# Macaron block: gated feed-forward, attention across head channels, gated feed-forward

A Trainium2 kernel in Tile, and a series of changes to it. Each change is traced through the code, then its result is given.

The kernel walks 32 tiles of 128 tokens through three phases, with layer norm on the vector and scalar engines and most transposes and the matrix products on the tensor engine. Two of the three column parts of most feed-forward products go through a seven-product Winograd scheme over tile pairs; the third part also carries the 64 centroid columns, whose softmax fills `qsel` and `best`. The cluster mask needs every tile, so unmasked products are parked in DRAM (`d1`, `d2`) and masked in the next phase, except for six tiles kept in SBUF at the end. Full-width activations rotate through 26 slots of the tag `row`, while `stage`, `attn` and `late` are opened one after another beside the lasting pools `const`, `data` and `small`. Tiles of one tag are first written in the order of the code, and semaphores generated from tile dependencies order the engines and DMAs.

## The reference

~~~python
import numpy as np
import jax
import jax.numpy as jnp
def _softmax(x, axis=-1):
    return jax.nn.softmax(x, axis=axis)
def _gelu(x):
    return jax.nn.gelu(x, approximate=True)
def _silu(x):
    return jax.nn.silu(x)
def _sigmoid(x):
    return jax.nn.sigmoid(x)
def _layernorm(x, axis=-1, eps=1e-05):
    m = jnp.mean(x, axis=axis, keepdims=True)
    v = jnp.var(x, axis=axis, keepdims=True)
    return (x - m) / jnp.sqrt(v + eps)
def _scatter_add(tgt, idx, src, axis=0):
    return tgt.at[idx].add(src)
def _segment_sum(src, seg, n):
    return jax.ops.segment_sum(src, seg, n)
kernel_name = 'mk_macaron_d1_jaxref_r4_1d75a3'
def setup_inputs(seed: int=0):
    np.random.seed(seed)
    _w = jnp.asarray
    def _L0_attn_setup():
        import jax, jax.numpy as jnp
        import numpy as np
        EMB = 1024
        HEADS = 32
        SCALE = 4
        D = EMB // HEADS
        HKV = HEADS // SCALE
        B, S = (2, 512)
        key = jax.random.key(seed)
        ks = jax.random.split(key, 7)
        std = 0.02
        return {'x': jax.random.normal(ks[0], (B, S, EMB), jnp.float32), 'Wq': jax.random.normal(ks[1], (EMB, D, HEADS), jnp.float32) * std, 'bq': jnp.zeros((D, HEADS), jnp.float32), 'Wk': jax.random.normal(ks[2], (EMB, D, HKV), jnp.float32) * std, 'bk': jnp.zeros((D, HKV), jnp.float32), 'Wv': jax.random.normal(ks[3], (EMB, D, HKV), jnp.float32) * std, 'bv': jnp.zeros((D, HKV), jnp.float32)}
    _L0_attn_in = _L0_attn_setup()
    def _L0_ffn_setup():
        import jax, jax.numpy as jnp
        import numpy as np
        IN_F = 1024
        OUT_F = 1024
        N_CLUSTERS = 64
        THRESHOLD = 0.01
        TEMPERATURE = 0.1
        BATCH, SEQ = (4, 512)
        key = jax.random.key(seed)
        k1, k2, k3, k4, k5 = jax.random.split(key, 5)
        s = 1.0 / np.sqrt(IN_F)
        return {'input': jax.random.normal(k1, (BATCH, SEQ, IN_F), dtype=jnp.float32), 'weight': jax.random.normal(k2, (OUT_F, IN_F), dtype=jnp.float32) * s, 'bias': jax.random.uniform(k3, (OUT_F,), dtype=jnp.float32, minval=-s, maxval=s), 'centroids': jax.random.normal(k4, (N_CLUSTERS, IN_F), dtype=jnp.float32) * s, 'assignments': jax.random.randint(k5, (OUT_F,), 0, N_CLUSTERS, dtype=jnp.int32)}
    _L0_ffn_in = _L0_ffn_setup()
    _d = {'L0_attn_x': _L0_attn_in['x'], 'L0_attn_Wq': _L0_attn_in['Wq'], 'L0_attn_bq': _L0_attn_in['bq'], 'L0_attn_Wk': _L0_attn_in['Wk'], 'L0_attn_bk': _L0_attn_in['bk'], 'L0_attn_Wv': _L0_attn_in['Wv'], 'L0_attn_bv': _L0_attn_in['bv'], 'L0_ffn_weight': _L0_ffn_in['weight'], 'L0_ffn_bias': _L0_ffn_in['bias'], 'L0_ffn_centroids': _L0_ffn_in['centroids'], 'L0_ffn_assignments': _L0_ffn_in['assignments']}
    _x0 = _d['L0_attn_x']
    _d['L0_attn_x'] = jax.random.normal(jax.random.fold_in(jax.random.key(seed), 1), (4, 1024, 1024), dtype=_x0.dtype)
    del _x0
    return _d
def reference(L0_attn_x, L0_attn_Wq, L0_attn_bq, L0_attn_Wk, L0_attn_bk, L0_attn_Wv, L0_attn_bv, L0_ffn_weight, L0_ffn_bias, L0_ffn_centroids, L0_ffn_assignments):
    def _L0_attn_ref(x, Wq, bq, Wk, bk, Wv, bv):
        import jax, jax.numpy as jnp
        import numpy as np
        EMB = 1024
        HEADS = 32
        SCALE = 4
        D = EMB // HEADS
        HKV = HEADS // SCALE
        B, S = (2, 512)
        q = jnp.einsum('bse,edh->bsdh', x, Wq) + bq
        k = jnp.einsum('bse,edh->bsdh', x, Wk) + bk
        v = jnp.einsum('bse,edh->bsdh', x, Wv) + bv
        k = jnp.repeat(k, SCALE, axis=-1)
        v = jnp.repeat(v, SCALE, axis=-1)
        scores = jnp.einsum('bsdh,bseh->bsde', q, k) / np.float32(np.sqrt(D))
        attn = jax.nn.softmax(scores, axis=-1)
        out = jnp.einsum('bsde,bseh->bsdh', attn, v)
        return out.reshape(x.shape[:-1] + (EMB,))
    def _L0_ffn_ref(input, weight, bias, centroids, assignments):
        import jax, jax.numpy as jnp
        import numpy as np
        IN_F = 1024
        OUT_F = 1024
        N_CLUSTERS = 64
        THRESHOLD = 0.01
        TEMPERATURE = 0.1
        BATCH, SEQ = (4, 512)
        shape = input.shape
        x = input.reshape(-1, shape[-1])
        dots = jax.nn.softmax(x @ centroids.T / TEMPERATURE, axis=-1)
        hits = dots > THRESHOLD
        query_sel = jnp.any(hits, axis=1)
        cluster_sel = jnp.any(hits, axis=0)
        row_sel = cluster_sel[assignments]
        dense = x @ weight.T + bias
        out = jnp.where(query_sel[:, None] & row_sel[None, :], dense, jnp.zeros((), dense.dtype))
        return out.reshape(*shape[:-1], -1)
    x = L0_attn_x
    x = x + 0.5 * _L0_ffn_ref(_layernorm(x, axis=-1), L0_ffn_weight, L0_ffn_bias, L0_ffn_centroids, L0_ffn_assignments)
    x = x + _L0_attn_ref(_layernorm(x, axis=-1), L0_attn_Wq, L0_attn_bq, L0_attn_Wk, L0_attn_bk, L0_attn_Wv, L0_attn_bv)
    x = x + 0.5 * _L0_ffn_ref(_layernorm(x, axis=-1), L0_ffn_weight, L0_ffn_bias, L0_ffn_centroids, L0_ffn_assignments)
    return x
_drawn_inputs = setup_inputs
def setup_inputs(seed=0):
    import zlib
    import numpy as np
    out = dict(_drawn_inputs(seed))
    spreads = {'L0_attn_bq': (0.0, 0.8), 'L0_attn_bk': (0.0, 0.8), 'L0_attn_bv': (0.0, 0.577)}
    factors = {'L0_ffn_bias': 4.42}
    for name, (base, spread) in spreads.items():
        noise = np.random.default_rng([zlib.crc32(name.encode()), seed]).standard_normal(out[name].shape)
        drawn = base * np.exp(spread * noise) if base else spread * noise
        out[name] = jnp.asarray(drawn.astype(out[name].dtype))
    for name, factor in factors.items():
        out[name] = (out[name] * factor).astype(out[name].dtype)
    return out
~~~

## The kernel

This version passes the check below.

~~~python
import math
from contextlib import ExitStack
import concourse.bass as bass
import concourse.tile as tile
from concourse import mybir
from concourse.masks import make_identity
from concourse._compat import with_exitstack
F32 = mybir.dt.float32
I32 = mybir.dt.int32
AF = mybir.ActivationFunctionType
ALU = mybir.AluOpType
AX = mybir.AxisListType
P = 128
EMB = 1024
KT = EMB // P
D = 32
HEADS = 32
HKV = 8
REP = HEADS // HKV
NCL = 64
EPS = 1e-5
THRESHOLD = 0.01
INV_TEMP = 10.0
QK_SCALE = 1.0 / math.sqrt(D)
NQKV = 3 * D * HKV
QROW = P // 4
NBLK = P // 16
HALF = 368
PARTS = ((0, HALF), (HALF, 2 * HALF), (2 * HALF, EMB + NCL))
KEPT = 6
ROWS = 26
@with_exitstack
def kernel_body(
    ctx: ExitStack,
    tc: tile.TileContext,
    x: bass.AP,
    wq: bass.AP,
    bq: bass.AP,
    wk: bass.AP,
    bk: bass.AP,
    wv: bass.AP,
    bv: bass.AP,
    w: bass.AP,
    bias: bass.AP,
    cent: bass.AP,
    assign: bass.AP,
    out: bass.AP,
):
    nc = tc.nc
    xf = x.flatten_outer_dims()
    of = out.flatten_outer_dims()
    NT = xf.shape[0] // P
    FIRST_KEPT = NT - KEPT
    const = ctx.enter_context(tc.tile_pool(name="const", bufs=1))
    data = ctx.enter_context(tc.tile_pool(name="data", bufs=1))
    small = ctx.enter_context(tc.tile_pool(name="small", bufs=2))
    psum = ctx.enter_context(tc.tile_pool(name="psum", bufs=1, space=bass.MemoryType.PSUM))
    dram = ctx.enter_context(tc.tile_pool(name="dram", bufs=1, space=bass.MemoryType.DRAM))
    ident = const.tile([P, P], F32, name="ident")
    make_identity(nc, ident)
    ones = const.tile([NCL, P], F32, name="ones")
    nc.vector.memset(ones, 1.0)
    eps = const.tile([P, 1], F32, name="eps")
    nc.vector.memset(eps, EPS)
    cidx_i = const.tile([NCL, 1], I32, name="cidx_i")
    nc.gpsimd.iota(cidx_i, pattern=[[0, 1]], base=0, channel_multiplier=1)
    cidx = const.tile([NCL, 1], F32, name="cidx")
    nc.vector.tensor_copy(cidx, cidx_i)
    tq = const.tile([P, 16], F32, name="tq")
    nc.gpsimd.memset(tq, 1.0)
    for base, sign in ((0, 1), (HKV - 1, -1)):
        nc.gpsimd.affine_select(
            out=tq,
            in_=tq,
            pattern=[[-sign * HKV, 16]],
            compare_op=ALU.is_ge,
            fill=0.0,
            base=base,
            channel_multiplier=sign,
        )
    tmask = const.tile([P, 4], F32, name="tmask")
    nc.vector.tensor_reduce(tmask, tq.rearrange("p (i t) -> p t i", t=4), AX.X, ALU.add)
    wc = const.tile([P, KT, EMB + NCL], F32, name="wc")
    wqkv = const.tile([P, KT, NQKV], F32, name="wqkv")
    brow = const.tile([P, EMB], F32, name="brow")
    bqkv = const.tile([P, NQKV], F32, name="bqkv")
    qsel = [const.tile([P, NT], F32, name=f"qsel{i}") for i in range(2)]
    best = [const.tile([P, NCL], F32, name=f"best{i}") for i in range(2)]
    for b in best:
        nc.vector.memset(b, 0.0)
    ctx.enter_context(tc.manual_schedule())
    xt, dt_, xT = {}, {}, {}
    d1 = [dram.tile([P, EMB], F32, tag=f"d1_{t}", name=f"d1_{t}") for t in range(NT)]
    xTd = [dram.tile([P, EMB], F32, tag=f"xTd_{t}", name=f"xTd_{t}") for t in range(NT)]
    d2 = [dram.tile([P, EMB], F32, tag=f"d2_{t}", name=f"d2_{t}") for t in range(NT)]
    y2 = [dram.tile([P, EMB], F32, tag=f"y2_{t}", name=f"y2_{t}") for t in range(NT)]
    def rows(ap, t):
        return ap[t * P : (t + 1) * P, :]
    def row(name):
        return data.tile([P, EMB], F32, tag="row", bufs=ROWS, name=name)
    def load_x(t, src, which):
        xt[t] = row(f"x{which}_{t}")
        nc.sync.dma_start(out=xt[t], in_=src)
    def bank(name):
        return psum.tile([P, 512], F32, tag="mm", bufs=4, name=name)
    def moments(src, name):
        st = small.tile([P, 2, 6], F32, tag="bn", name=f"bn_{name}")
        for i in range(2):
            nc.vector.bn_stats(st[:, i, :], src[:, i * 512 : (i + 1) * 512])
        mv = small.tile([P, 2], F32, tag="mv", bufs=3, name=f"mv_{name}")
        nc.vector.bn_aggr(mv, st.rearrange("p a b -> p (a b)"))
        nc.scalar.activation(mv[:, 1:2], mv[:, 1:2], AF.Sqrt, bias=eps)
        return mv
    def normed(src, mv, name):
        sc = small.tile([P, 2], F32, tag="sc", bufs=3, name=f"sc_{name}")
        nc.vector.reciprocal(sc[:, 0:1], mv[:, 1:2])
        nc.vector.tensor_scalar(sc[:, 1:2], mv[:, 0:1], sc[:, 0:1], -1.0, ALU.mult, ALU.mult)
        xn = row(f"xn_{name}")
        nc.scalar.activation(xn, src, AF.Identity, bias=sc[:, 1:2], scale=sc[:, 0:1])
        return xn
    def transposed(xn, name):
        t_ = row(f"xT_{name}").rearrange("p (k c) -> p k c", c=P)
        for h in range(2):
            tp = bank(f"tp_{name}_{h}").rearrange("p (j c) -> p j c", j=4)
            for j in range(4):
                k = 4 * h + j
                nc.tensor.transpose(tp[:, j, :], xn[:, k * P : (k + 1) * P], ident)
            nc.scalar.copy(t_[:, 4 * h : 4 * h + 4, :], tp)
        return t_
    def product(src, wts, lo, hi, name):
        p = bank(name)[:, : hi - lo]
        for k in range(KT):
            nc.tensor.matmul(p, src[:, k, :], wts[:, k, lo:hi], start=(k == 0), stop=(k == KT - 1))
        return p
    def ffn_part(src, i, dst, name):
        lo, hi = PARTS[i]
        p = product(src, wc, lo, hi, f"ff_{name}_{i}")
        hi = min(hi, EMB)
        nc.vector.tensor_tensor(dst[:, lo:hi], p[:, : hi - lo], brow[:, lo:hi], ALU.add)
        return p[:, hi - lo : hi - lo + NCL] if i == 2 else None
    def rest(t):
        for i in range(2):
            ffn_part(xT[t], i, dt_[t], f"3_{t}")
        del xT[t]
    def weight_sums(pool, name):
        w11, w12 = wc[:, :4, :HALF], wc[:, :4, HALF : 2 * HALF]
        w21, w22 = wc[:, 4:, :HALF], wc[:, 4:, HALF : 2 * HALF]
        ts = [pool.tile([P, 4, HALF], F32, tag=f"ws{i}", name=f"ws{i}_{name}") for i in range(4)]
        t1, t2, t3, t4 = ts
        sub = ALU.subtract
        nc.gpsimd.tensor_tensor(t1, w12, w11, sub)
        nc.gpsimd.tensor_tensor(t2, w22, t1, sub)
        nc.gpsimd.tensor_tensor(t4, w21, t2, sub)
        nc.gpsimd.tensor_tensor(t3, w22, w12, sub)
        bstep = pool.tile([P, HALF], F32, tag="bstep", name=f"bstep_{name}")
        nc.gpsimd.tensor_tensor(bstep, brow[:, HALF : 2 * HALF], brow[:, :HALF], sub)
        return ts, bstep
    def token_sums(a, b, name):
        a11, a12, a21, a22 = xT[a][:, :4], xT[a][:, 4:], xT[b][:, :4], xT[b][:, 4:]
        ss = []
        for i in range(2):
            r = row(f"ts{i}_{name}_{a}").rearrange("p (h k c) -> p h k c", h=2, k=4)
            ss += [r[:, 0], r[:, 1]]
        s1, s2, s3, s4 = ss
        sub = ALU.subtract
        nc.gpsimd.tensor_tensor(s1, a21, a22, ALU.add)
        nc.gpsimd.tensor_tensor(s2, s1, a11, sub)
        nc.gpsimd.tensor_tensor(s3, a11, a21, sub)
        nc.gpsimd.tensor_tensor(s4, a12, s2, sub)
        return ss
    def winograd(a, b, ss, ts, pool, name):
        s1, s2, s3, s4 = ss
        (t1, t2, t3, t4), bstep = ts
        a11, a12, a22 = xT[a][:, :4], xT[a][:, 4:], xT[b][:, 4:]
        w11, w21, w22 = wc[:, :4, :HALF], wc[:, 4:, :HALF], wc[:, 4:, HALF : 2 * HALF]
        ca, cb = (dt_[t][:, : 2 * HALF].rearrange("p (h c) -> p h c", h=2) for t in (a, b))
        add = ALU.add
        def prod(i, src, wts, onto=None):
            ps = onto
            if onto is None:
                ps = pool.tile([P, 512], F32, tag="st", bufs=4, name=f"st{i}_{name}_{a}")[:, :HALF]
            for k in range(4):
                nc.tensor.matmul(
                    ps,
                    src[:, k, :],
                    wts[:, k, :],
                    start=(k == 0 and onto is None),
                    stop=(k == 3),
                    skip_group_check=onto is not None,
                )
            return ps
        p1 = prod(1, a11, w11)
        nc.vector.tensor_tensor(ca[:, 0], p1, brow[:, :HALF], add)
        yield
        p = prod(6, s2, t2)
        nc.vector.tensor_tensor(ca[:, 1], p, ca[:, 0], add)
        yield
        p = prod(7, s3, t3)
        nc.vector.tensor_tensor(cb[:, 0], p, ca[:, 1], add)
        nc.vector.tensor_tensor(cb[:, 1], cb[:, 0], bstep, add)
        nc.vector.tensor_tensor(ca[:, 1], ca[:, 1], bstep, add)
        yield
        p = prod(4, a22, t4)
        nc.vector.tensor_tensor(cb[:, 0], p, cb[:, 0], add)
        yield
        p5 = prod(5, s1, t1)
        nc.vector.tensor_tensor(cb[:, 1], p5, cb[:, 1], add)
        yield
        prod(2, a12, w21, onto=p1)
        nc.vector.tensor_tensor(ca[:, 0], p1, brow[:, :HALF], add)
        yield
        prod(3, s4, w22, onto=p5)
        nc.vector.tensor_tensor(ca[:, 1], p5, ca[:, 1], add)
        del xT[a], xT[b]
        yield
    def gate(ps, t, which):
        nm = f"{which}_{t}"
        mx = small.tile([P, 1], F32, tag="gmx", name=f"gmx_{nm}")
        nc.vector.tensor_reduce(mx, ps, AX.X, ALU.max)
        e = small.tile([P, NCL], F32, tag="ge", name=f"ge_{nm}")
        nc.vector.tensor_scalar(e, ps, mx, None, ALU.subtract)
        nc.scalar.activation(e, e, AF.Exp, scale=INV_TEMP)
        return e
    def gated(e, t, which):
        nm = f"{which}_{t}"
        sm = small.tile([P, 1], F32, tag="gsm", name=f"gsm_{nm}")
        nc.vector.tensor_reduce(sm, e, AX.X, ALU.add)
        nc.vector.reciprocal(sm, sm)
        nc.vector.tensor_scalar(e, e, sm, None, ALU.mult)
        top = small.tile([P, 1], F32, tag="gtop", name=f"gtop_{nm}")
        nc.vector.tensor_reduce(top, e, AX.X, ALU.max)
        nc.vector.tensor_scalar(qsel[which][:, t : t + 1], top, THRESHOLD, None, ALU.is_gt)
        nc.vector.tensor_tensor(best[which], best[which], e, ALU.max)
    hot = const.tile([NCL, EMB], F32, name="hot")
    def cluster_mask(which):
        bT = bank(f"bT_{which}")[:NCL, :P]
        nc.tensor.transpose(bT, best[which], ident)
        top = small.tile([NCL, 1], F32, tag="ctop", name=f"ctop_{which}")
        nc.vector.tensor_reduce(top, bT, AX.X, ALU.max)
        csel = small.tile([NCL, 1], F32, tag="csel", name=f"csel_{which}")
        nc.vector.tensor_scalar(csel, top, THRESHOLD, 0.5, ALU.is_gt, ALU.mult)
        csel_b = small.tile([NCL, P], F32, tag="cselb", bufs=1, name=f"cselb_{which}")
        nc.vector.tensor_scalar(csel_b, ones, csel, None, ALU.mult)
        return csel_b
    def row_mask(csel_b, which):
        m = const.tile([P, EMB], F32, tag="mask", name=f"mask_{which}")
        for h in range(2):
            hs = slice(h * 512, (h + 1) * 512)
            ps = bank(f"pm_{which}_{h}")
            nc.tensor.matmul(ps, csel_b, hot[:, hs], start=True, stop=True)
            nc.vector.tensor_copy(m[:, hs], ps)
        return m
    def masked(d, t, which, mask, sl=slice(0, EMB)):
        nc.vector.scalar_tensor_tensor(
            d[:, sl], d[:, sl], qsel[which][:, t : t + 1], mask[:, sl], ALU.mult, ALU.mult
        )
    def load_2(t):
        load_x(t, rows(xf, t), 2)
        dt_[t] = row(f"d2_{t}")
        nc.sync.dma_start(out=dt_[t], in_=d1[t])
    def first_added(t):
        masked(dt_[t], t, 0, mask)
        nc.gpsimd.tensor_tensor(xt[t], xt[t], dt_.pop(t), ALU.add)
    def by_head(row, i):
        return row.rearrange("p (h w d) -> p w d h", h=HKV, w=3)[:, i]
    with (
        tc.tile_pool(name="stage", bufs=1) as stage,
        tc.tile_pool(name="psum1", bufs=1, space=bass.MemoryType.PSUM) as psum1,
    ):
        ORDER = (7, 6, 5, 0, 1, 2, 3, 4)
        load_x(0, rows(xf, 0), 1)
        cn = row("cn")[:NCL]
        nc.sync.dma_start(out=cn, in_=cent)
        wn = {}
        for c in ORDER:
            wn[c] = row(f"wn{c}")
            nc.sync.dma_start(out=wn[c], in_=rows(w, c))
            if c == 5:
                load_x(1, rows(xf, 1), 1)
                nc.sync.dma_start(out=brow, in_=bias.partition_broadcast(P))
        for t in (2, 3):
            load_x(t, rows(xf, t), 1)
        xn = {0: normed(xt[0], moments(xt[0], "1_0"), "1_0")}
        for h in range(2):
            tp = bank(f"tpc{h}")[:, : 4 * NCL].rearrange("p (j c) -> p j c", j=4)
            for j in range(4):
                k = 4 * h + j
                nc.tensor.transpose(tp[:, j, :], cn[:, k * P : (k + 1) * P], ident[:NCL, :NCL])
            nc.vector.tensor_copy(wc[:, 4 * h : 4 * h + 4, EMB:], tp)
        def columns(c):
            for h in range(2):
                tp = bank(f"tpw{c}_{h}").rearrange("p (j c) -> p j c", j=4)
                for j in range(4):
                    k = 4 * h + j
                    nc.tensor.transpose(tp[:, j, :], wn[c][:, k * P : (k + 1) * P], ident)
                dst = wc[:, 4 * h : 4 * h + 4, c * P : (c + 1) * P]
                if h == 0:
                    nc.vector.tensor_copy(dst, tp)
                else:
                    nc.scalar.copy(dst, tp)
        for c in ORDER[:3]:
            columns(c)
        xT[0] = transposed(xn.pop(0), "1_0")
        def weights(step):
            if step < KT:
                k = step
                qn = row(f"qn{k}").rearrange("p (c r) -> p c r", r=REP)
                nc.sync.dma_start(
                    out=qn, in_=wq[k * P : (k + 1) * P].rearrange("p d (g r) -> p (d g) r", r=REP)
                )
                yield
                nc.vector.tensor_reduce(
                    by_head(wqkv[:, k, :], 0),
                    qn.rearrange("p (d g) r -> p d g r", g=HKV),
                    AX.X,
                    ALU.add,
                )
            elif step < 2 * KT:
                k = step - KT
                kvs = row(f"kv{k}")
                kv = {i: kvs[:, (i - 1) * D * HKV : i * D * HKV] for i in (1, 2)}
                for i, src in ((1, wk), (2, wv)):
                    nc.sync.dma_start(
                        out=kv[i], in_=src[k * P : (k + 1) * P].rearrange("p d h -> p (d h)")
                    )
                yield
                for i in kv:
                    nc.gpsimd.tensor_copy(
                        by_head(wqkv[:, k, :], i), kv[i].rearrange("p (d h) -> p d h", h=HKV)
                    )
            elif step == 2 * KT:
                bn = row("bn_q").rearrange("p (c r) -> p c r", r=REP)
                nc.sync.dma_start(
                    out=bn.rearrange("p c r -> p (c r)"),
                    in_=bq.rearrange("d h -> (d h)").partition_broadcast(P),
                )
                bss = row("bs")
                bs = {i: bss[:, (i - 1) * D * HKV : i * D * HKV] for i in (1, 2)}
                for i, src in ((1, bk), (2, bv)):
                    nc.sync.dma_start(
                        out=bs[i], in_=src.rearrange("d h -> (d h)").partition_broadcast(P)
                    )
                yield
                nc.vector.tensor_reduce(
                    by_head(bqkv, 0), bn.rearrange("p (d g) r -> p d g r", g=HKV), AX.X, ALU.add
                )
                for i in bs:
                    nc.gpsimd.tensor_copy(
                        by_head(bqkv, i), bs[i].rearrange("p (d h) -> p d h", h=HKV)
                    )
            elif step == 2 * KT + 1:
                asg = data.tile([P, EMB], I32, tag="row", bufs=ROWS, name="asg")[:NCL]
                nc.sync.dma_start(out=asg, in_=assign.partition_broadcast(NCL))
                yield
                nc.vector.tensor_copy(hot, asg)
                nc.vector.tensor_scalar(hot, hot, cidx, None, ALU.is_equal)
        AHEAD = 4
        pending = iter(())
        for t in range(NT):
            if t + AHEAD < NT:
                load_x(t + AHEAD, rows(xf, t + AHEAD), 1)
            dt_[t] = row(f"d1_{t}")
            e = gate(ffn_part(xT[t], 2, dt_[t], f"1_{t}"), t, 0)
            if t == 0:
                xn[1] = normed(xt[1], moments(xt[1], "1_1"), "1_1")
                for c in ORDER[3:]:
                    columns(c)
                ts = weight_sums(stage, 1)
                xT[1] = transposed(xn.pop(1), "1_1")
                xn[2] = normed(xt[2], moments(xt[2], "1_2"), "1_2")
            if t + 2 < NT:
                xT[t + 2] = transposed(xn.pop(t + 2), f"1_{t + 2}")
            if t + 3 < NT:
                mv = moments(xt[t + 3], f"1_{t + 3}")
            gated(e, t, 0)
            if t + 3 < NT:
                xn[t + 3] = normed(xt[t + 3], mv, f"1_{t + 3}")
            if t >= 2:
                a = t - t % 2 - 2
                if t % 2 == 0:
                    steps = winograd(a, a + 1, ss, ts, psum1, 1)
                for _ in range(4 - t % 2):
                    next(steps)
                if t % 2 == 1:
                    for i in (a, a + 1):
                        nc.gpsimd.dma_start(out=d1[i], in_=dt_.pop(i))
            if t % 2 == 1:
                ss = token_sums(t - 1, t, 1)
            for _ in pending:
                pass
            pending = weights(t)
            next(pending, None)
        xn2, xT2 = {}, {}
        for t in range(4):
            load_2(t)
        a = NT - 2
        steps = winograd(a, a + 1, ss, ts, psum1, 1)
        clusters = cluster_mask(0)
        next(steps)
        mask = row_mask(clusters, 0)
        first_added(0)
        next(steps)
        first_added(1)
        next(steps)
        mv = moments(xt[0], "2_0")
        next(steps)
        first_added(2)
        xn2[0] = normed(xt[0], mv, "2_0")
        next(steps)
        mv = moments(xt[1], "2_1")
        next(steps)
        xT2[0] = transposed(xn2.pop(0), "2_0")
        xn2[1] = normed(xt[1], mv, "2_1")
        next(steps)
        for i in (a, a + 1):
            nc.gpsimd.dma_start(out=d1[i], in_=dt_.pop(i))
    with (
        tc.tile_pool(name="attn", bufs=1) as attn,
        tc.tile_pool(name="psum2", bufs=1, space=bass.MemoryType.PSUM) as psum2,
    ):
        def project(src, t, between):
            sb = attn.tile([P, NQKV], F32, tag="qkv", name=f"qkv{t}")
            half = NQKV // 2
            for lo in (0, half):
                p = product(src, wqkv, lo, lo + half, f"pq{t}_{lo}")
                hs = slice(lo, lo + half)
                nc.vector.tensor_tensor(sb[:, hs], p, bqkv[:, hs], ALU.add)
                if lo == 0:
                    between()
            flat = dram.tile([P, NQKV], F32, tag="qkvd", bufs=3, name=f"qkvd{t}")
            nc.sync.dma_start(out=flat, in_=sb)
            return flat
        def rearranged(flat, t):
            qk = attn.tile([P, NBLK, 2 * D], F32, tag="qk", bufs=2, name=f"qk{t}")
            nc.sync.dma_start(
                out=qk, in_=flat.rearrange("(b c) (h w) -> (c h) b w", c=16, h=HKV)[:, :, : 2 * D]
            )
            v = attn.tile([P, NBLK, D], F32, tag="v", bufs=2, name=f"v{t}")
            fv = flat.rearrange("(j b c) (h w) -> j (c h) b w", j=4, c=4, h=HKV)
            for j in range(4):
                nc.sync.dma_start(out=v[strip(j)], in_=fv[j][:, :, 2 * D :])
            return qk, v
        def keys(qk, t):
            kd = attn.tile([P, NBLK, 4, D], F32, tag="kd", name=f"kd{t}")
            nc.gpsimd.tensor_tensor(
                kd,
                qk[:, :, D:].unsqueeze(2).to_broadcast([P, NBLK, 4, D]),
                tmask.unsqueeze(1).unsqueeze(3).to_broadcast([P, NBLK, 4, D]),
                ALU.mult,
            )
            return kd
        def values(v, t):
            vt = attn.tile([P, NBLK, QROW], F32, tag="vt", name=f"vt{t}")
            nc.vector.transpose(vt.rearrange("p b c -> p (b c)"), v.rearrange("p b c -> p (b c)"))
            return vt
        def strip(i):
            return slice(i * QROW, (i + 1) * QROW)
        def scores(qk, kd, t):
            ps = psum2.tile([P, 4, 2, 256], F32, tag="att", name=f"sc{t}")
            for m in range(2):
                for j in range(4):
                    for i in range(4):
                        nc.tensor.matmul(
                            ps[strip(j), i, m, :P],
                            qk[strip(i), 2 * j + m, :D],
                            kd[strip(i), 2 * j + m].rearrange("p t e -> p (t e)"),
                            start=True,
                            stop=True,
                        )
            pv = ps[:, :, :, :P].rearrange("p i m (t e) -> p (i m) t e", e=D)
            mx = small.tile([P, NBLK, 4], F32, tag="amx", name=f"amx{t}")
            nc.vector.tensor_reduce(mx, pv, AX.X, ALU.max)
            s = attn.tile([P, NBLK, 4, D], F32, tag="s", name=f"s{t}")
            nc.vector.tensor_tensor(
                s, pv, mx.unsqueeze(3).to_broadcast([P, NBLK, 4, D]), ALU.subtract
            )
            return s
        def weighted(s, t):
            st = attn.tile([P, NBLK, 4, D], F32, tag="stt", name=f"stt{t}")
            nc.vector.transpose(
                st.rearrange("p b t d -> p (b t d)"), s.rearrange("p b t e -> p (b t e)")
            )
            sm = small.tile([P, 2, 4, 4], F32, tag="asm", name=f"asm{t}")
            nc.vector.tensor_reduce(
                sm.rearrange("p m i t -> p i m t"),
                s.rearrange("p (i m) t e -> p i m t e", m=2),
                AX.X,
                ALU.add,
            )
            rs = small.tile([P, D], F32, tag="rs", bufs=3, name=f"rs{t}")
            nc.vector.transpose(rs, sm.rearrange("p m i t -> p (m i t)"))
            nc.vector.reciprocal(rs, rs)
            return st, rs
        def attend(st, vt, t):
            po = psum2.tile([P, 4, 2, 256], F32, tag="att", name=f"po{t}")
            for m in range(2):
                for i in range(4):
                    for j in range(4):
                        nc.tensor.matmul(
                            po[strip(i), j, m, :P],
                            vt[strip(j), 4 * m + i, :],
                            st[strip(j), 2 * i + m].rearrange("p t d -> p (t d)"),
                            start=True,
                            stop=True,
                        )
            pv = po.rearrange("p j m (t d) -> p (j m) t d", d=D)
            o = attn.tile([P, NBLK, D], F32, tag="o", bufs=2, name=f"o{t}")
            nc.vector.tensor_scalar(o, pv[:, :, 0, :], tmask[:, 0:1], None, ALU.mult)
            for i in range(1, 4):
                nc.vector.scalar_tensor_tensor(
                    o, pv[:, :, i, :], tmask[:, i : i + 1], o, ALU.mult, ALU.add
                )
            flat = dram.tile([P, HKV, D], F32, tag="od", bufs=3, name=f"od{t}")
            nc.sync.dma_start(out=flat.rearrange("(b c) h d -> (c h) b d", c=16), in_=o)
            return flat
        def returned(flat, t):
            ot = attn.tile([P, HKV, D], F32, tag="ot", bufs=2, name=f"ot{t}")
            nc.sync.dma_start(out=ot, in_=flat)
            return ot
        def second_added(ot, rs, t):
            nc.gpsimd.tensor_tensor(ot, ot, rs.unsqueeze(1).to_broadcast([P, HKV, D]), ALU.mult)
            xv = xt[t].rearrange("p (d g r) -> p d g r", g=HKV, r=REP)
            ov = ot.rearrange("p g d -> p d g").unsqueeze(3).to_broadcast([P, D, HKV, REP])
            nc.gpsimd.tensor_tensor(xv, xv, ov, ALU.add)
        xn3, flat, qkv, kd, st, rs, ot = {}, {}, {}, {}, {}, {}, {}
        e = None
        def has(t):
            return 0 <= t < NT
        def store_2(a):
            lo = PARTS[2][0]
            nc.gpsimd.dma_start(out=d2[a][:, lo:], in_=dt_.pop(a)[:, lo:])
            nc.gpsimd.dma_start(out=xTd[a], in_=xT.pop(a).rearrange("p k c -> p (k c)"))
        for s in range(NT + 5):
            b, g, f, a = s - 2, s - 3, s - 4, s - 5
            if has(s + 4):
                load_2(s + 4)
            if has(b):
                sc = scores(qkv[b][0], kd.pop(b), b)
            if has(s + 1):
                xT2[s + 1] = transposed(xn2.pop(s + 1), f"2_{s + 1}")
            if has(b):
                nc.scalar.activation(sc, sc, AF.Exp, scale=QK_SCALE)
            if has(s - 1):
                kd[s - 1] = keys(qkv[s - 1][0], s - 1)
            if has(g):
                second_added(ot.pop(g), rs.pop(g), g)
            if g >= 0 and g < FIRST_KEPT:
                nc.gpsimd.dma_start(out=y2[g], in_=xt[g])
            if has(a - 1):
                gated(e, a - 1, 1)
                if a - 1 < FIRST_KEPT:
                    store_2(a - 1)
            if has(s + 2):
                mv = moments(xt[s + 2], f"2_{s + 2}")
            if has(b):
                st, rs[b] = weighted(sc, b)
            if has(s + 2):
                xn2[s + 2] = normed(xt[s + 2], mv, f"2_{s + 2}")
            if has(g):
                mv = moments(xt[g], f"3_{g}")
            def between():
                if has(s + 3):
                    first_added(s + 3)
                if has(g):
                    xn3[g] = normed(xt[g], mv, f"3_{g}")
            if has(s):
                flat[s] = project(xT2.pop(s), s, between)
            else:
                if s < NT + 4:
                    rest(s - 6)
                between()
            if has(b):
                fo = attend(st, qkv.pop(b)[1], b)
            if has(s):
                qkv[s] = rearranged(flat.pop(s), s)
            if has(b):
                ot[b] = returned(fo, b)
            if has(s - 1):
                qkv[s - 1] = (qkv[s - 1][0], values(qkv[s - 1][1], s - 1))
            if has(f):
                xT[f] = transposed(xn3.pop(f), f"3_{f}")
            if has(a):
                dt_[a] = row(f"d3_{a}")
                e = gate(ffn_part(xT[a], 2, dt_[a], f"3_{a}"), a, 1)
    with (
        tc.tile_pool(name="late", bufs=1) as late,
        tc.tile_pool(name="psum3", bufs=1, space=bass.MemoryType.PSUM) as psum3,
    ):
        def load_3(t):
            load_x(t, y2[t], 3)
            dt_[t] = row(f"d4_{t}")
            xT[t] = row(f"xT_4_{t}").rearrange("p (k c) -> p k c", c=P)
            nc.sync.dma_start(out=xT[t], in_=xTd[t].rearrange("p (k c) -> p k c", c=P))
            lo = PARTS[2][0]
            nc.sync.dma_start(out=dt_[t][:, lo:], in_=d2[t][:, lo:])
        def added(t, sl=slice(0, EMB)):
            masked(dt_[t], t, 1, mask, sl)
            nc.vector.tensor_tensor(xt[t][:, sl], xt[t][:, sl], dt_[t][:, sl], ALU.add)
            nc.scalar.dma_start(out=rows(of, t)[:, sl], in_=xt[t][:, sl])
        gated(e, NT - 1, 1)
        ts = weight_sums(late, 2)
        for t in range(2):
            load_3(t)
        t = NT - 2
        ffn_part(xT[t], 0, dt_[t], f"3_{t}")
        clusters = cluster_mask(1)
        ffn_part(xT.pop(t), 1, dt_[t], f"3_{t}")
        ss = token_sums(0, 1, 2)
        mask = row_mask(clusters, 1)
        rest(NT - 1)
        for t in range(2, 4):
            load_3(t)
        kept = iter(range(FIRST_KEPT, NT))
        for a in range(0, FIRST_KEPT, 2):
            last = a + 2 == FIRST_KEPT
            for t in (a + 4, a + 5):
                if t < FIRST_KEPT:
                    load_3(t)
            steps = winograd(a, a + 1, ss, ts, psum3, 3)
            if not last:
                ss = token_sums(a + 2, a + 3, 2)
            for i in range(7):
                next(steps)
                if i in (1, 3, 5):
                    for t in kept:
                        added(t)
                        break
                if last:
                    tail = slice(2 * HALF, EMB)
                    part = slice(0, HALF), slice(HALF, 2 * HALF)
                    for t, sl in {
                        0: ((a, tail),),
                        1: ((a + 1, tail),),
                        3: ((a + 1, part[0]),),
                        4: ((a + 1, part[1]),),
                        5: ((a, part[0]),),
                        6: ((a, part[1]),),
                    }.get(i, ()):
                        added(t, sl)
            if not last:
                added(a)
                added(a + 1)
_INS = [
    "L0_attn_x",
    "L0_attn_Wq",
    "L0_attn_bq",
    "L0_attn_Wk",
    "L0_attn_bk",
    "L0_attn_Wv",
    "L0_attn_bv",
    "L0_ffn_weight",
    "L0_ffn_bias",
    "L0_ffn_centroids",
    "L0_ffn_assignments",
]
_OUTS = [((4, 1024, 1024), "float32")]
def kernel(**inputs):
    import numpy as _np
    import concourse.bacc as _bacc
    import concourse.tile as _tile
    from concourse import mybir as _mybir
    from concourse.bass_utils import run_bass_kernel_spmd as _run
    nc = _bacc.Bacc("TRN2", target_bir_lowering=False, num_devices=1)
    arrays, args = {}, []
    for name in _INS:
        a = _np.ascontiguousarray(inputs[name])
        arrays[f"in_{name}_dram"] = a
        args.append(
            nc.dram_tensor(
                f"in_{name}_dram", a.shape, _mybir.dt.from_np(a.dtype), kind="ExternalInput"
            ).ap()
        )
    for i, (shape, dtype) in enumerate(_OUTS):
        dt = _mybir.dt.from_np(_np.dtype(dtype))
        args.append(nc.dram_tensor(f"out_{i}_dram", shape, dt, kind="ExternalOutput").ap())
    with _tile.TileContext(nc) as tc:
        kernel_body(tc, *args)
    r = _run(nc, [arrays], core_ids=[0])
    return r.results[0]["out_0_dram"]
~~~

## The check

Each version is built for the chip and then run in the instruction-level simulator with its race detector on. The run must end, and the outputs must be finite and agree with the reference within bounds. A version can fail by a data race (a PSUM bank conflict among them), a semaphore race, a deadlock, NaN or inf, wrong values, a read of memory that it has not written, or a refusal by the build. The simulator fills memory that was never written with NaN and refuses most reads of bytes that still belong to an earlier tile. Tile gives a tile its slot at its first write; tiles of one tag take their slots in the order in which the code first writes them, while other ready work may be reordered; a deadlock over slots is found when the kernel is built.

## Change 1, to the kernel above

~~~diff
--- before.py
+++ after.py
@@ -610,7 +610,8 @@
         rest(NT - 1)
         for t in range(2, 4):
             load_3(t)
-        kept = iter(range(FIRST_KEPT, NT))
+        for t in range(FIRST_KEPT, NT):
+            added(t)
         for a in range(0, FIRST_KEPT, 2):
             last = a + 2 == FIRST_KEPT
             for t in (a + 4, a + 5):
@@ -621,10 +622,6 @@
                 ss = token_sums(a + 2, a + 3, 2)
             for i in range(7):
                 next(steps)
-                if i in (1, 3, 5):
-                    for t in kept:
-                        added(t)
-                        break
                 if last:
                     tail = slice(2 * HALF, EMB)
                     part = slice(0, HALF), slice(HALF, 2 * HALF)
~~~

The change applies `added(t)` to all six kept tiles in one loop ahead of the final Winograd loop, in place of interleaving three of them per pass between its steps. Two things are to be checked: whether `dt_[t]`, `qsel[1]` and `mask` are fully written for every kept `t` before `added(t)` reads them, and whether the `row` slots for `load_3` and `token_sums` become free without a circular wait.

`PARTS` splits a row at columns 368 and 736. For t = 26 to 31 the `s` loop writes the third part with `ffn_part(xT[a], 2, ...)`. `rest(s - 6)` writes the other two for 26 to 29 at s = 32 to 35; the two `ffn_part` calls on tile 30 and `rest(NT - 1)` cover 30 and 31. `gated(e, NT - 1, 1)` fills the last column of `qsel[1]`, and `row_mask(clusters, 1)` fills both halves of `mask`. All of these stand above the new loop, so `added(t)` depends on completed writers, and each kept tile is added once.

Tag `row` has 26 slots. The block starts with 14 live: six `x2`, six `d3`, and `xT` of 30 and 31. Two `load_3` calls make 20; `xT[30]` goes, `token_sums(0, 1, 2)` takes two, `xT[31]` goes, leaving 20; two more loads make 26. The new loop releases 12, leaving 14. Each pass takes at most 6 + 2, peaking at 22, and releases eight. Every slot's last reader precedes its next writer in the code, so no wait circle forms.

Verdict: it passes the check.

Result: the version passed the check.

## Change 2, on top of change 1

~~~diff
--- before.py
+++ after.py
@@ -317,9 +317,9 @@
                 )
             elif step < 2 * KT:
                 k = step - KT
-                kvs = row(f"kv{k}")
-                kv = {i: kvs[:, (i - 1) * D * HKV : i * D * HKV] for i in (1, 2)}
+                kv = {}
                 for i, src in ((1, wk), (2, wv)):
+                    kv[i] = stage.tile([P, D * HKV], F32, tag="kvst", bufs=3, name=f"kv{i}_{k}")
                     nc.sync.dma_start(
                         out=kv[i], in_=src[k * P : (k + 1) * P].rearrange("p d h -> p (d h)")
                     )
~~~

The change stages each `wk` and `wv` slice in its own `[P, D * HKV]` tile from `stage`, under tag `kvst` with three buffers, in place of two 256-column slices of one `row` tile. Two things are to be checked: whether `stage` with the `kvst` slots fits in SBUF beside the other open pools, and whether each `kvst` slot is reused only after the `gpsimd.tensor_copy` reading it.

`stage` already holds four `ws` tiles of 4 × 368 × 4 = 5,888 B per partition and `bstep` of 1,472 B, 25,024 B in all. Tag `kvst` adds three slots of 256 × 4 = 1,024 B, which makes 28,096 B. The pools open around it are `const` with 76,736 B, `small` with 2,560 B and `data` with 26 × 4,096 = 106,496 B. `data` does not shrink, since `ROWS` is still 26 although `kv` no longer draws on it. These three sum to 185,792 B. The Trainium skill's "SBUF — State Buffer" leaves 208 KiB, 212,992 B, after the DMA scratch, so at most 27,200 B are free. `stage` exceeds that by 896 B or more.

For reuse, `for _ in pending` issues both `gpsimd.tensor_copy` reads of a step before `next(pending, None)` issues the next two loads. A slot is released only after its readers, so the rotation of 16 tiles is ordered correctly. The refusal comes from space alone, when `stage` is placed.

Verdict: the build refuses it.

Result: the version was refused by the build.

~~~text
ValueError: Not enough space for pool "stage" with 27.4375 kb per partition, max_allocated=0 in MemoryType.SB. There was 26.40625 kb per partition left
  Pool allocated at kernel.py:267
  line 674, in kernel: kernel_body(tc, *args)
~~~

## Change 3, to the kernel above

~~~diff
--- before.py
+++ after.py
@@ -317,9 +317,9 @@
                 )
             elif step < 2 * KT:
                 k = step - KT
-                kvs = row(f"kv{k}")
-                kv = {i: kvs[:, (i - 1) * D * HKV : i * D * HKV] for i in (1, 2)}
+                kv = {}
                 for i, src in ((1, wk), (2, wv)):
+                    kv[i] = stage.tile([P, D * HKV], F32, tag="kvst", bufs=3, name=f"kv{i}_{k}")
                     nc.sync.dma_start(
                         out=kv[i], in_=src[k * P : (k + 1) * P].rearrange("p d h -> p (d h)")
                     )
~~~

The change gives the `wk` and `wv` loads in `weights` separate tiles from `stage`, tag `kvst`, `bufs=3`, where both loads shared one `row` tile. Two things are to be checked: whether two `kvst` tiles per step can rotate through three slots without a deadlock or an early overwrite, and whether the added slots fit in SBUF while `const`, `data`, `small` and `stage` are open.

`weights(t)` issues a step's two loads and stops at `yield`. On the next trip `for _ in pending` issues both `gpsimd.tensor_copy` reads, and only then do `pending = weights(t)` and `next(pending, None)` start the next pair. The eight `kv` steps thus pass 16 tiles through three slots with at most two unread at any point in the code. A slot waits only on copies issued earlier, so the rotation neither blocks nor overwrites.

Each `kvst` slot is 32 × 8 × 4 = 1,024 B per partition, so the tag adds 3,072 B to `stage`. The four `ws` tiles take 4 × 5,888 = 23,552 B and `bstep` 1,472 B, which brings the pool to 28,096 B. Beside it lie `const` with 76,736 B, `small` with 2,560 B and `data` with 106,496 B; `data` keeps its 26 `row` slots whatever `kv` uses. The Trainium skill's "SBUF — State Buffer" gives about 208 KiB usable, of which 185,792 B are taken. About 27,000 B remain, less than `stage` asks, so the build refuses the pool.

Verdict: the build refuses it.

Result: the version was refused by the build.

~~~text
ValueError: Not enough space for pool "stage" with 27.4375 kb per partition, max_allocated=0 in MemoryType.SB. There was 26.40625 kb per partition left
  Pool allocated at kernel.py:267
  line 677, in kernel: kernel_body(tc, *args)
~~~
